# A change to a kernel

A Trainium2 kernel in raw Bass for eight cores. Each change is traced through the code before it is run; then its result is given, and at the end why.

## The inputs

From the reference program:

~~~python
kernel_name = 'mk_seq_postln_d1_jaxref_1024_1dc81e'
def setup_inputs(seed: int = 0):
    np.random.seed(seed)
    _w = jnp.asarray
    def _L0_attn_setup():
        import jax, jax.numpy as jnp
        import numpy as np
        N_HEADS = 16
        CHUNK = 128
        def _phi(x):
            return jax.nn.elu(x) + 1.0
        key = jax.random.key(seed)
        ks = jax.random.split(key, 5)
        d = 1024
        scale = (2.0 / (d + d)) ** 0.5
        W = lambda k: jax.random.normal(k, (d, d), jnp.float32) * scale
        return {'x': jax.random.normal(ks[0], (4, 4096, d), jnp.float32), 'Wq': W(ks[1]), 'bq': jnp.zeros((d,), jnp.float32), 'Wk': W(ks[2]), 'bk': jnp.zeros((d,), jnp.float32), 'Wv': W(ks[3]), 'bv': jnp.zeros((d,), jnp.float32), 'Wo': W(ks[4]), 'bo': jnp.zeros((d,), jnp.float32)}
    _L0_attn_in = _L0_attn_setup()
    def _L0_ffn_setup():
        import jax, jax.numpy as jnp
        import numpy as np
        TOP_K = 2
        key = jax.random.key(seed)
        k1, k2, k3 = jax.random.split(key, 3)
        B, S, H, E = (4, 2048, 1024, 8)
        x = jax.random.normal(k1, (B, S, H), dtype=jnp.float32)
        gate_w = jax.random.normal(k2, (E, H), dtype=jnp.float32) / np.sqrt(H)
        gate_b = jnp.zeros((E,), dtype=jnp.float32)
        expert_w = jax.random.normal(k3, (E, H, H), dtype=jnp.float32) / np.sqrt(H)
        expert_b = jnp.zeros((E, H), dtype=jnp.float32)
        return {'x': x, 'gate_w': gate_w, 'gate_b': gate_b, 'expert_w': expert_w, 'expert_b': expert_b}
    _L0_ffn_in = _L0_ffn_setup()
    _d = {
        "L0_attn_x": _L0_attn_in["x"],
        "L0_attn_Wq": _L0_attn_in["Wq"],
        "L0_attn_bq": _L0_attn_in["bq"],
        "L0_attn_Wk": _L0_attn_in["Wk"],
        "L0_attn_bk": _L0_attn_in["bk"],
        "L0_attn_Wv": _L0_attn_in["Wv"],
        "L0_attn_bv": _L0_attn_in["bv"],
        "L0_attn_Wo": _L0_attn_in["Wo"],
        "L0_attn_bo": _L0_attn_in["bo"],
        "L0_ffn_gate_w": _L0_ffn_in["gate_w"],
        "L0_ffn_gate_b": _L0_ffn_in["gate_b"],
        "L0_ffn_expert_w": _L0_ffn_in["expert_w"],
        "L0_ffn_expert_b": _L0_ffn_in["expert_b"],
    }
    _x0 = _d["L0_attn_x"]
    _d["L0_attn_x"] = jax.random.normal(jax.random.fold_in(jax.random.key(seed), 1), (8, 4096, 1024), dtype=_x0.dtype)
    del _x0
    return _d
~~~

## The kernel

This version passes the check below.

~~~python
import numpy as np
from contextlib import ExitStack
import concourse.bass as bass
import concourse.mybir as mybir
from concourse.bass_utils import run_bass_kernel_spmd
F32 = mybir.dt.float32
BF16 = mybir.dt.bfloat16
I32 = mybir.dt.int32
U32 = mybir.dt.uint32
AF = mybir.ActivationFunctionType
ALU = mybir.AluOpType
AX = mybir.AxisListType
S = 4096
DM = 1024
NE = 8
KB = 8
NCH = 32
NSC = 8
CAP = 4096
NROW = NE * CAP + 128
NT = 39
NDYN = 31
FW = 1048
F_TOK, F_POS, F_GATE = 1040, 1041, 1043
BW = 1056
OOB = 1 << 20
EPS = 1e-5
W_AT = 16512
ORDER = [0, 1, 2, 4, 5, 6, 3, 7]
C_TRI, C_IOTA, C_B16, C_B32, C_P, C_T1 = 0, 128, 144, 160, 176, 177
C_BQ, C_BK, C_BV, C_GB, C_GW, C_TOK = 178, 186, 194, 202, 210, 274
C_N = 306
class Streams:
    def __init__(self, nc, es):
        self.nc = nc
        self.es = es
        self.q = {k: [] for k in ("PE", "DVE", "ACT", "POOL", "SP")}
        self.sem = {}
        self.seen = {k: {} for k in self.q}
    def _sem(self, name):
        if name not in self.sem:
            self.sem[name] = [self.es.enter_context(self.nc.semaphore(name)), 0]
        return self.sem[name]
    def wait(self, eng, *toks):
        for tok in toks:
            if tok is None or tok[1] <= 0:
                continue
            name, val = tok
            if self.seen[eng].get(name, 0) >= val:
                continue
            self.seen[eng][name] = val
            h = self._sem(name)[0]
            self.q[eng].append(lambda e, h=h, v=val: e.wait_ge(h, v))
    def op(self, eng, fn, inc=None, k=1):
        if inc is None:
            self.q[eng].append(fn)
            return None
        s = self._sem(inc)
        s[1] += k
        h = s[0]
        self.q[eng].append(lambda e, fn=fn, h=h, k=k: fn(e).then_inc(h, k))
        return (inc, s[1])
    def last(self, name):
        return (name, self._sem(name)[1])
def build():
    nc = bass.Bass("TRN2", target_bir_lowering=False)
    ext = lambda n, sh, d=F32: nc.dram_tensor(n, sh, d, kind="ExternalInput").ap()
    dx = ext("x", [S, DM])
    dxt = ext("xt", [NSC, 128, KB, 512])
    dw = [ext(n, [128, KB, DM]) for n in ("wq", "wk", "wv", "wo")]
    dew = ext("ew", [NE, 128, KB, DM])
    deb = ext("eb", [NE, DM])
    dbo = ext("bo", [128, DM])
    dcb = ext("cb", [128, C_N])
    dcc = ext("cc", [128, 256])
    dout = nc.dram_tensor("out", [S, DM], F32, kind="ExternalOutput").ap()
    drm = lambda n, sh, d: nc.dram_tensor(n, sh, d, kind="Internal").ap()
    escr = drm("escr", [NE, 128, KB * DM], BF16)
    xs = drm("xs", [NROW, BW], BF16)
    xfd = drm("xfd", [NROW, FW], F32)
    y2d = drm("y2d", [S, DM], F32)
    es = ExitStack()
    sb = lambda n, sh, d: es.enter_context(nc.sbuf_tensor(n, sh, d))
    W = [sb(f"W{k}", [128, 8 * DM], BF16) for k in range(KB)]
    wcol = lambda m, k, c0, n: W[k][:, m * DM + c0: m * DM + c0 + n]
    xt = [[wcol(4, k, j * 512, 512) for k in range(KB)] for j in range(2)]
    qt = [[wcol(5, f, j * 512, 512) for f in range(KB)] for j in range(2)]
    kt = [[wcol(6, f, j * 512, 512) for f in range(KB)] for j in range(2)]
    msc = [[wcol(7, 2 * j + hf, 0, 1024) for hf in range(2)] for j in range(2)]
    attn = [wcol(7, 4 + j, 0, 1024) for j in range(2)]
    attnT = [wcol(7, 6 + j, 0, 1024) for j in range(2)]
    AR = sb("AR", [128, 18144], F32)
    ar_at = [0]
    def area(n, d=F32):
        per = 1 if d == F32 else 2
        lo = ar_at[0] * per
        ar_at[0] += n // per
        return (AR[:] if d == F32 else AR[:].bitcast(d))[:, lo:lo + n]
    vext_t = area(8320, BF16)
    vext = lambda j, c: vext_t[:, j * 4160 + c * 1040: j * 4160 + (c + 1) * 1040]
    tmp = area(2048)
    x0c = [area(1024) for j in range(2)]
    ktm = [area(1024, BF16) for j in range(2)]
    x1b = [area(BW, BF16) for j in range(3)]
    x1T = [area(1024, BF16) for j in range(2)]
    cbc = area(1024)
    S_b = [area(1040, BF16) for j in range(2)]
    xf = [area(FW) for j in range(4)][::-1]
    padt = xf[3]
    ar_end = ar_at[0]
    ar_at[0] = 0
    NXT, NXF, NY = 6, 8, 4
    xTb = [area(1024, BF16) for j in range(NXT)]
    XF = [area(FW) for j in range(NXF)]
    Y = [area(1024) for j in range(NY)]
    xb = [area(1040, BF16) for j in range(2)]
    assert ar_end == 18144 and ar_at[0] <= ar_end - FW
    S_f = sb("S_f", [128, 520], F32)
    cb = sb("cbs", [128, C_N], F32)
    id_b = sb("id_b", [128, 128], BF16)
    stri_b = sb("stri_b", [128, 128], BF16)
    ones_b = sb("ones_b", [128, 128], BF16)
    gw_b = sb("gw_b", [128, 64], BF16)
    eb16 = sb("eb16", [16, 1024], BF16)
    tok_i = sb("tok_i", [128, 32], I32)
    acc16 = [sb(f"acc16{j}", [128, 16], BF16) for j in range(2)]
    lnst = [sb(f"lnst{j}", [128, 12], F32) for j in range(3)]
    mnv = [sb(f"mnv{j}", [128, 2], F32) for j in range(3)]
    rstd = [sb(f"rstd{j}", [128, 1], F32) for j in range(3)]
    nmr = [sb(f"nmr{j}", [128, 1], F32) for j in range(3)]
    epst = sb("epst", [128, 1], F32)
    nht = sb("nht", [128, 1], F32)
    rden = [sb(f"rden{j}", [128, 16], F32) for j in range(2)]
    lg = [sb(f"lg{j}", [128, 8], F32) for j in range(2)]
    ngm = [sb(f"ngm{j}", [128, 1], F32) for j in range(2)]
    eg = [sb(f"eg{j}", [128, 8], F32) for j in range(2)]
    sg = [sb(f"sg{j}", [128, 1], F32) for j in range(2)]
    rg = [sb(f"rg{j}", [128, 1], F32) for j in range(2)]
    t8 = [sb(f"t8{j}", [128, 8], F32) for j in range(2)]
    ix8 = [sb(f"ix8{j}", [128, 8], U32) for j in range(2)]
    ixf = [sb(f"ixf{j}", [128, 2], F32) for j in range(2)]
    oh = [sb(f"oh{j}", [128, 16], BF16) for j in range(2)]
    pr = [sb(f"pr{j}", [128, 16], F32) for j in range(2)]
    wT = [sb(f"wT{j}", [16, 128], BF16) for j in range(2)]
    st16 = lambda i: S_f[:, i * 16:(i + 1) * 16]
    st16i = lambda i: S_f[:].bitcast(I32)[:, i * 16:(i + 1) * 16]
    nf, cum, le, len_, pp, pidx = [st16(i) for i in range(6)]
    ni, nx, up, pad_i = [st16i(i) for i in range(6, 10)]
    ecol, scol = S_f[:, 160:162], S_f[:, 162:164]
    tab = S_f[:].bitcast(I32)[:, 164:168]
    PS = es.enter_context(nc.psum_tensor("PS", [128, 4096], F32))
    PSB = PS[:].bitcast(BF16)
    bank = lambda b, n=512: PS[:, b * 512: b * 512 + n]
    bankb = lambda b: PSB[:, b * 1024:(b + 1) * 1024]
    Q = Streams(nc, es)
    bfree = {b: [] for b in range(8)}
    ring = [0]
    def take():
        b = 4 + ring[0] % 4
        ring[0] += 1
        Q.wait("PE", *bfree[b])
        return b
    def dma(eng, sem, out, in_):
        return Q.op(eng, lambda e: e.dma_start(out, in_), inc=sem, k=16)
    limits = {}
    def limit(e, n):
        if n not in limits:
            r = e.alloc_register(f"limit{n}")
            e.reg_mov(r, n)
            limits[n] = r
        return limits[n]
    def scatter(sem, out, idx, in_, last):
        return Q.op("POOL", lambda e: e.indirect_dma_start(
            out=out, out_offset=bass.IndirectOffsetOnAxis(ap=idx, axis=0),
            in_=in_, in_offset=None, bounds_check=limit(e, last), oob_is_err=False),
            inc=sem, k=16)
    def gather(sem, out, in_, idx, last):
        return Q.op("POOL", lambda e: e.indirect_dma_start(
            out=out, out_offset=None, in_=in_,
            in_offset=bass.IndirectOffsetOnAxis(ap=idx, axis=0),
            bounds_check=limit(e, last), oob_is_err=False), inc=sem, k=16)
    v_cb = dma("SP", "dcb", cb[:], dcb)
    v_bo = dma("SP", "dbo", cbc, dbo)
    dma("POOL", "dcc", id_b[:], dcc[:, 0:128])
    v_cc = dma("POOL", "dcc", stri_b[:], dcc[:, 128:256])
    first = [None] * KB
    for k in range(KB):
        dma("POOL", f"dq{k}", xt[0][k], dxt[0, :, k, :])
        first[k] = dma("POOL", f"dq{k}", wcol(0, k, 0, DM), dw[0][:, k, :])
    xt_tok = {0: None}
    def load_xt(s, free):
        Q.wait("POOL", *free)
        j = s % 2
        for k in range(KB):
            xt_tok[s] = dma("POOL", f"dxt{j}", xt[j][k], dxt[s, :, k, :])
    load_xt(1, [])
    for k in range(KB):
        wk_tok = dma("POOL", "dk", wcol(1, k, 0, DM), dw[1][:, k, :])
    for k in range(KB):
        wv_tok = dma("POOL", "dv", wcol(2, k, 0, DM), dw[2][:, k, :])
    for k in range(KB):
        wo_tok = dma("POOL", "dwo", wcol(3, k, 0, DM), dw[3][:, k, :])
    dma("POOL", "deb", eb16[0:8, :], deb)
    v_eb = dma("POOL", "deb", eb16[8:16, :], deb)
    Q.op("DVE", lambda e: e.memset(vext_t, 1.0), inc="cdv")
    Q.op("DVE", lambda e: e.memset(S_f[:], 0.0), inc="cdv")
    Q.op("DVE", lambda e: e.memset(S_b[0], 0.0), inc="cdv")
    Q.op("DVE", lambda e: e.memset(S_b[1], 0.0), inc="cdv")
    Q.op("DVE", lambda e: e.memset(ones_b[:], 1.0), inc="cdv")
    Q.op("DVE", lambda e: e.memset(epst[:], EPS), inc="cdv")
    Q.op("DVE", lambda e: e.memset(nht[:], -0.5), inc="cdv")
    def make_pad(tile):
        v0 = Q.op("DVE", lambda e: e.memset(tile, 0.0), inc="cdv")
        Q.wait("DVE", v0)
        Q.op("DVE", lambda e: e.memset(tile.bitcast(I32)[:, 512:513], OOB), inc="cdv")
        return Q.op("DVE", lambda e: e.memset(
            tile.bitcast(I32)[:, F_TOK:F_TOK + 1], OOB), inc="cdv")
    v_pad = make_pad(padt)
    for j in range(3):
        v_pad = Q.op("DVE", lambda e, j=j: e.memset(x1b[j][:, 1024:BW], 0.0), inc="cdv")
        v_pad = Q.op("DVE", lambda e, j=j: e.memset(xf[j][:, 1024:FW], 0.0), inc="cdv")
    Q.wait("DVE", v_cb)
    Q.op("DVE", lambda e: e.tensor_copy(gw_b[:], cb[:, C_GW:C_GW + 64]), inc="cdv")
    Q.op("DVE", lambda e: e.tensor_copy(tok_i[:], cb[:, C_TOK:C_TOK + 32]), inc="cdv")
    v_const = Q.op("DVE", lambda e: e.tensor_copy(
        acc16[0][:], cb[:, C_B32:C_B32 + 16]), inc="cdv")
    v_bvb = Q.op("DVE", lambda e: e.tensor_copy(
        x1b[0][:, 0:1024].rearrange("p (k m) -> p k m", m=128),
        cb[:, C_BV:C_BV + 8].unsqueeze(2).broadcast_to([128, 8, 128])), inc="cdv")
    acc_tok = [v_const, None]
    Q.wait("ACT", v_cb)
    Q.wait("PE", v_const, v_cc)
    Q.wait("ACT", v_const)
    Q.wait("POOL", v_const)
    zb0 = padt.bitcast(BF16)[:, 0:BW]
    ini_tok = [None]
    def init_rows(e_i, after):
        r = slice(e_i * CAP, e_i * CAP + 128)
        Q.wait("SP", v_pad, after)
        dma("SP", "dini", xs[r, :], zb0)
        ini_tok[0] = dma("SP", "dini", xfd[r, :], padt)
        xf_free[3] = [ini_tok[0]]
    qt_tok = [[None] * KB, [None] * KB]
    kt_tok = [[None] * KB, [None] * KB]
    qt_free = [[], []]
    kt_free = [[], []]
    v_tok = [[[None, None] for _ in range(4)] for _ in range(2)]
    v_free = [[[] for _ in range(4)] for _ in range(2)]
    et_free = [None, None]
    et_n = [0]
    unit_done = {}
    def unit_mm(s, u, b, k):
        j = s % 2
        if u < 16:
            m, f = u // 8, u % 8
            lt = wcol(m, k, f * 128, 128)
            rh = xt[j][k]
        else:
            c, hh = (u - 16) // 2, u % 2
            lt = xt[j][k][:, c * 128:(c + 1) * 128]
            rh = wcol(2, k, hh * 512, 512)
        return Q.op("PE", lambda e: e.matmul(bank(b), lt, rh, start=(k == 0),
                                             stop=(k == KB - 1)),
                    inc="cpe" if k == KB - 1 else None)
    def unit_out(s, u, b, vpe):
        j = s % 2
        unit_done[(s, u)] = vpe
        if u < 16:
            m, f = u // 8, u % 8
            dst = (qt, kt)[m][j][f]
            bc = cb[:, (C_BQ, C_BK)[m] + f:(C_BQ, C_BK)[m] + f + 1]
            i = et_n[0] % 2
            et_n[0] += 1
            e1 = tmp[:, i * 1024:i * 1024 + 512]
            e2 = tmp[:, i * 1024 + 512:(i + 1) * 1024]
            Q.wait("ACT", vpe, et_free[i])
            Q.op("ACT", lambda e: e.activation(e1, bank(b), AF.Exp, bias=bc), inc="cac")
            va = Q.op("ACT", lambda e: e.activation(e2, bank(b), AF.Relu, bias=bc),
                      inc="cac")
            bfree[b] = [va]
            Q.wait("DVE", va, *(qt_free, kt_free)[m][j])
            vd = Q.op("DVE", lambda e: e.scalar_tensor_tensor(
                dst, e1, 1.0, e2, ALU.min, ALU.add), inc="cdv")
            et_free[i] = vd
            (qt_tok, kt_tok)[m][j][f] = vd
        else:
            c, hh = (u - 16) // 2, u % 2
            dst = vext(j, c)[:, hh * 520:(hh + 1) * 520].rearrange(
                "p (h w) -> p h w", w=65)[:, :, 0:64]
            Q.wait("ACT", vpe, *v_free[j][c])
            va = Q.op("ACT", lambda e: e.activation(
                dst, bank(b).rearrange("p (h w) -> p h w", w=64), AF.Copy), inc="cac")
            bfree[b] = [va]
            v_tok[j][c][hh] = va
    def unit(s, u):
        b = take()
        Q.wait("PE", xt_tok[s])
        vpe = None
        for k in range(KB):
            vpe = unit_mm(s, u, b, k)
        unit_out(s, u, b, vpe)
    done = [None] * 8
    for k in range(KB):
        Q.wait("PE", first[k])
        for i in range(8):
            done[i] = unit_mm(0, i, i, k)
    for i in range(8):
        unit_out(0, i, i, done[i])
    for s, us, tok in ((1, range(0, 8), xt_tok[1]), (0, range(8, 16), wk_tok),
                       (0, range(16, 18), wv_tok)):
        Q.wait("PE", tok)
        for u in us:
            i = u % 8
            Q.wait("PE", *bfree[i])
            for k in range(KB):
                vpe = unit_mm(s, u, i, k)
            unit_out(s, u, i, vpe)
    Id = id_b[:]
    ktm_tok, ktm_free = [None, None], [None, None]
    msc_tok, msc_free = [[None, None], [None, None]], [None, None]
    attn_tok, attn_free = [None, None], [None, None]
    attnT_tok, attnT_free = [None, None], [None, None]
    sb_tok = {}
    sf_tok = [None, None]
    sb_free = [None, None]
    rden_tok = [None, None]
    x0_set, x0_free = {}, [None, None]
    x0_add = {}
    res_tok, bn_tok, ln_tok, x1b_tok = {}, {}, {}, {}
    xf_free = [[], [], [], []]
    x1b_free = [[], [], []]
    x1T_tok, x1T_free = {}, [None, None]
    gate_tok, oh_tok, fac_tok = {}, {}, {}
    small_free = [[], []]
    pos_tok, meta_tok = {}, {}
    oh_free = [[], []]
    def preset_x0(g):
        Q.wait("SP", x0_free[g % 2], c_tok[0])
        x0_set[g] = dma("SP", f"dc{g % 2}", x0c[g % 2], cbc)
    def add_x0(g):
        Q.wait("POOL", x0_set[g])
        x0_add[g] = Q.op("POOL", lambda e: e.dma_start(
            x0c[g % 2], dx[g * 128:(g + 1) * 128, :], accum_op=ALU.add),
            inc=f"dx{g % 2}", k=16)
    def stage_kt(g):
        p, c, j = (g // 4) % 2, g % 4, g % 2
        b = take()
        vpe = None
        for f in range(KB):
            Q.wait("PE", kt_tok[p][f])
            vpe = Q.op("PE", lambda e, f=f: e.transpose(
                bankb(b)[:, f * 128:(f + 1) * 128],
                kt[p][f][:, c * 128:(c + 1) * 128], Id),
                inc="cpe" if f == KB - 1 else None)
        Q.wait("DVE", vpe, ktm_free[j])
        ktm_tok[j] = Q.op("DVE", lambda e: e.tensor_copy(ktm[j], bankb(b)), inc="cdv")
        bfree[b] = [ktm_tok[j]]
    def stage_scores(g):
        p, c, j = (g // 4) % 2, g % 4, g % 2
        done = [None, None]
        for hf in range(2):
            Q.wait("PE", *bfree[2 * hf], *bfree[2 * hf + 1])
            for jj in range(4):
                f = hf * 4 + jj
                Q.wait("PE", qt_tok[p][f], kt_tok[p][f])
                for par in range(2):
                    r = slice(par * 64, par * 64 + 64)
                    cc = slice(c * 128, (c + 1) * 128)
                    o = PS[:, (2 * hf + par) * 512 + jj * 128:
                           (2 * hf + par) * 512 + (jj + 1) * 128]
                    done[hf] = Q.op("PE", lambda e, o=o, r=r, cc=cc, f=f: e.matmul(
                        o, kt[p][f][r, cc], qt[p][f][r, cc], start=True, stop=True),
                        inc="cpe" if (jj, par) == (3, 1) else None)
        for hf in range(2):
            Q.wait("DVE", done[hf], msc_free[j])
            msc_tok[j][hf] = Q.op("DVE", lambda e, hf=hf: e.tensor_tensor(
                msc[j][hf].rearrange("p (h w) -> p h w", w=128),
                PS[:, hf * 1024:(hf + 1) * 1024].rearrange("p (h w) -> p h w", w=128),
                cb[:, C_TRI:C_TRI + 128].unsqueeze(1).broadcast_to([128, 8, 128]),
                ALU.mult), inc="cdv")
            bfree[2 * hf] = bfree[2 * hf + 1] = [msc_tok[j][hf]]
        if c == 3:
            kt_free[p] = [done[1]]
    def stage_numden(g):
        p, c, j = (g // 4) % 2, g % 4, g % 2
        Sb = S_b[(g + 1) % 2]
        vx = vext(p, c)
        if g > 0:
            Q.wait("PE", *sb_tok[g - 1])
        vnd = None
        for hf in range(2):
            Q.wait("PE", msc_tok[j][hf], *v_tok[p][c])
            Q.wait("PE", *bfree[2 * hf], *bfree[2 * hf + 1])
            for jj in range(4):
                f = hf * 4 + jj
                col = (2 * hf + jj // 2) * 512 + (jj % 2) * 130
                qp = qt[p][f][:, c * 128:(c + 1) * 128]
                Q.op("PE", lambda e, col=col, qp=qp, f=f: e.matmul(
                    PS[:, col:col + 130], qp, Sb[:, f * 130:(f + 1) * 130],
                    start=True, stop=False))
                for par in range(2):
                    h = 2 * f + par
                    mc = par * 512 + jj * 128
                    vnd = Q.op("PE", lambda e, col=col, par=par, h=h, mc=mc, hf=hf: e.matmul(
                        PS[:, col + par * 65: col + par * 65 + 65],
                        msc[j][hf][:, mc:mc + 128], vx[:, h * 65:(h + 1) * 65],
                        start=False, stop=(par == 1)),
                        inc="cpe" if (hf, jj, par) == (1, 3, 1) else None)
        msc_free[j] = vnd
        sb_free[(g + 1) % 2] = vnd
        if c == 3:
            qt_free[p] = [vnd]
        num = PS[:, 0:2048].rearrange("p (b w) -> p b w", w=512)[:, :, 0:260].rearrange(
            "p b (h w) -> p b h w", w=65)
        Q.wait("DVE", vnd, rden_tok[j])
        vr = Q.op("DVE", lambda e: e.reciprocal(
            rden[j][:].rearrange("p (b h w) -> p b h w", h=4, w=1),
            num[:, :, :, 64:65]), inc="cdv")
        Q.wait("DVE", vr, attn_free[j])
        vd = Q.op("DVE", lambda e: e.tensor_tensor(
            attn[j].rearrange("p (b h w) -> p b h w", h=4, w=64),
            num[:, :, :, 0:64],
            rden[j][:].rearrange("p (b h w) -> p b h w", h=4, w=1).broadcast_to(
                [128, 4, 4, 64]), ALU.mult), inc="cdv")
        attn_tok[j] = vd
        for b in range(4):
            bfree[b] = [vd]
    def stage_state(g):
        p, c, j = (g // 4) % 2, g % 4, g % 2
        vx = vext(p, c)
        Q.wait("PE", ktm_tok[j], *v_tok[p][c])
        vpe = None
        for hf in range(2):
            b = take()
            for jj in range(4):
                for par in range(2):
                    h = hf * 8 + 2 * jj + par
                    vpe = Q.op("PE", lambda e, b=b, jj=jj, par=par, h=h: e.matmul(
                        PS[par * 64:par * 64 + 64, b * 512 + jj * 65: b * 512 + jj * 65 + 65],
                        ktm[j][:, h * 64:(h + 1) * 64], vx[:, h * 65:(h + 1) * 65],
                        start=True, stop=True),
                        inc="cpe" if (jj, par) == (3, 1) else None)
            sl = slice(hf * 260, hf * 260 + 260)
            Q.wait("DVE", vpe, sf_tok[hf], *(sb_tok[g - 1] if g > 0 else []))
            sf_tok[hf] = Q.op("DVE", lambda e, b=b, sl=sl: e.tensor_tensor(
                S_f[:, sl], bank(b, 260), S_f[:, sl], ALU.add), inc="cdv")
            bfree[b] = [sf_tok[hf]]
        ktm_free[j] = vpe
        v_free[p][c] = [vpe]
        out = []
        for par in range(2):
            r = slice(par * 64, par * 64 + 64)
            Q.wait("ACT", *sf_tok, sb_free[j])
            out.append(Q.op("ACT", lambda e, r=r, par=par: e.activation(
                S_b[j][r, :].rearrange("p (f w) -> p f w", w=130)[:, :, par * 65:par * 65 + 65],
                S_f[r, :].rearrange("p (f w) -> p f w", w=65), AF.Copy), inc="cac"))
        sb_tok[g] = out
    def stage_attnT(g):
        j = g % 2
        b = take()
        Q.wait("PE", attn_tok[j])
        vpe = None
        for f in range(KB):
            vpe = Q.op("PE", lambda e, f=f: e.transpose(
                bankb(b)[:, f * 128:(f + 1) * 128],
                attn[j][:, f * 128:(f + 1) * 128], Id),
                inc="cpe" if f == KB - 1 else None)
        attn_free[j] = vpe
        Q.wait("ACT", vpe, attnT_free[j])
        attnT_tok[j] = Q.op("ACT", lambda e: e.activation(attnT[j], bankb(b), AF.Copy),
                            inc="cac")
        bfree[b] = [attnT_tok[j]]
    def stage_oproj(g):
        j, x, y = g % 2, g % 4, g % 3
        Q.wait("PE", attnT_tok[j], wo_tok)
        vb = None
        for hh in range(2):
            b = take()
            vpe = None
            for k in range(KB):
                vpe = Q.op("PE", lambda e, b=b, k=k, hh=hh: e.matmul(
                    bank(b), attnT[j][:, k * 128:(k + 1) * 128],
                    wcol(3, k, hh * 512, 512),
                    start=(k == 0), stop=(k == KB - 1)),
                    inc="cpe" if k == KB - 1 else None)
            sl = slice(hh * 512, (hh + 1) * 512)
            Q.wait("DVE", vpe, x0_add[g], *xf_free[x])
            vr = Q.op("DVE", lambda e, b=b, sl=sl: e.tensor_tensor(
                xf[x][:, sl], bank(b), x0c[j][:, sl], ALU.add), inc="cdv")
            bfree[b] = [vr]
            Q.wait("DVE", vr)
            vb = Q.op("DVE", lambda e, sl=sl, hh=hh: e.bn_stats(
                lnst[y][:, hh * 6:(hh + 1) * 6], xf[x][:, sl]), inc="cdv")
            x0_free[j] = vr
        attnT_free[j] = vpe
        Q.wait("DVE", vb)
        va = Q.op("DVE", lambda e: e.bn_aggr(mnv[y][:], lnst[y][:]), inc="cdv")
        Q.wait("POOL", va)
        ve = Q.op("POOL", lambda e: e.tensor_tensor(
            rstd[y][:], mnv[y][:, 1:2], epst[:], ALU.add), inc="cpl")
        Q.wait("POOL", ve)
        vp = Q.op("POOL", lambda e: e.tensor_tensor(
            rstd[y][:], rstd[y][:], nht[:], ALU.pow), inc="cpl")
        Q.wait("POOL", vp)
        res_tok[g] = Q.op("POOL", lambda e: e.tensor_scalar(
            nmr[y][:], mnv[y][:, 0:1], rstd[y][:, 0:1], -1.0, ALU.mult, op1=ALU.mult),
            inc="cpl")
    def stage_ln(g):
        x, y, z = g % 4, g % 3, g % 3
        val = xf[x][:, 0:1024]
        Q.wait("ACT", res_tok[g], *x1b_free[z])
        x1b_tok[g] = Q.op("ACT", lambda e: e.activation(
            x1b[z][:, 0:1024], val, AF.Identity, bias=nmr[y][:, 0:1],
            scale=rstd[y][:, 0:1]), inc="cac")
        Q.wait("ACT", x1b_tok[g])
        ln_tok[g] = Q.op("ACT", lambda e: e.activation(
            val, val, AF.Identity, bias=nmr[y][:, 0:1], scale=rstd[y][:, 0:1]),
            inc="cac")
    def stage_x1T(g):
        x, j = g % 3, g % 2
        b = take()
        Q.wait("PE", x1b_tok[g])
        vpe = None
        for f in range(KB):
            vpe = Q.op("PE", lambda e, f=f: e.transpose(
                bankb(b)[:, f * 128:(f + 1) * 128],
                x1b[x][:, f * 128:(f + 1) * 128], Id),
                inc="cpe" if f == KB - 1 else None)
        x1b_free[x] = [vpe]
        Q.wait("ACT", vpe, x1T_free[j])
        x1T_tok[g] = Q.op("ACT", lambda e: e.activation(x1T[j], bankb(b), AF.Copy),
                          inc="cac")
        bfree[b] = [x1T_tok[g]]
    def stage_gate(g):
        j = g % 2
        b = take()
        Q.wait("PE", x1T_tok[g])
        vpe = None
        for k in range(KB):
            vpe = Q.op("PE", lambda e, k=k: e.matmul(
                bank(b, 8), x1T[j][:, k * 128:(k + 1) * 128],
                gw_b[:, k * 8:(k + 1) * 8], start=(k == 0), stop=(k == KB - 1)),
                inc="cpe" if k == KB - 1 else None)
        x1T_free[j] = vpe
        Q.wait("DVE", vpe, *small_free[j])
        vl = Q.op("DVE", lambda e: e.tensor_tensor(
            lg[j][:], bank(b, 8), cb[:, C_GB:C_GB + 8], ALU.add), inc="cdv")
        bfree[b] = [vl]
        Q.wait("DVE", vl)
        vm = Q.op("DVE", lambda e: e.reduce_max(ngm[j][:], lg[j][:], AX.X, negate=True),
                  inc="cdv")
        Q.wait("ACT", vm)
        gate_tok[g] = Q.op("ACT", lambda e: e.activation(
            eg[j][:], lg[j][:], AF.Exp, bias=ngm[j][:, 0:1], accum_out=sg[j][:]),
            inc="cac")
    def stage_top2(g):
        j, x = g % 2, g % 4
        Q.wait("DVE", gate_tok[g])
        vr = Q.op("DVE", lambda e: e.reciprocal(rg[j][:], sg[j][:]), inc="cdv")
        vt = Q.op("DVE", lambda e: e.max(t8[j][:], eg[j][:]), inc="cdv")
        Q.wait("DVE", vr, vt)
        vi = Q.op("DVE", lambda e: e.max_index(ix8[j][:], t8[j][:], eg[j][:]), inc="cdv")
        vg = Q.op("DVE", lambda e: e.tensor_scalar(
            xf[x][:, F_GATE:F_GATE + 2], t8[j][:, 0:2], rg[j][:, 0:1], None, ALU.mult),
            inc="cdv")
        Q.wait("DVE", vi)
        vf = Q.op("DVE", lambda e: e.tensor_copy(ixf[j][:], ix8[j][:, 0:2]), inc="cdv")
        Q.wait("DVE", vf, *oh_free[j])
        vo = Q.op("DVE", lambda e: e.tensor_tensor(
            oh[j][:].rearrange("p (l e) -> p l e", e=8),
            cb[:, C_IOTA:C_IOTA + 16].rearrange("p (l e) -> p l e", e=8),
            ixf[j][:].unsqueeze(2).broadcast_to([128, 2, 8]), ALU.is_equal), inc="cdv")
        oh_tok[g] = vo
        Q.wait("DVE", vo)
        fac_tok[g] = Q.op("DVE", lambda e: e.tensor_tensor(
            xf[x][:, 1024:1040].rearrange("p (l e) -> p l e", e=8),
            oh[j][:].rearrange("p (l e) -> p l e", e=8),
            t8[j][:, 0:2].unsqueeze(2).broadcast_to([128, 2, 8]), ALU.mult), inc="cdv")
        small_free[j] = [fac_tok[g], vg]
    def stage_rank(g):
        j, x = g % 2, g % 4
        b = take()
        Q.wait("PE", oh_tok[g], acc_tok[j])
        Q.op("PE", lambda e: e.matmul(bank(b, 16), stri_b[:], oh[j][:],
                                      start=True, stop=False))
        vpe = Q.op("PE", lambda e: e.matmul(bank(b, 16), ones_b[:], acc16[j][:],
                                            start=False, stop=True), inc="cpe")
        Q.wait("DVE", acc_tok[j], oh_tok[g], acc_free[1 - j])
        acc_tok[1 - j] = Q.op("DVE", lambda e: e.tensor_tensor(
            acc16[1 - j][:], acc16[j][:], oh[j][:], ALU.add), inc="cdv")
        acc_free[j] = vpe
        Q.wait("DVE", vpe, meta_tok[g])
        vp = Q.op("DVE", lambda e: e.tensor_tensor(
            pr[j][:], bank(b, 16), oh[j][:], ALU.mult), inc="cdv")
        bfree[b] = [vp]
        oh_free[j] = [vpe]
        Q.wait("DVE", vp)
        vq = Q.op("DVE", lambda e: e.tensor_reduce(
            ixf[j][:], pr[j][:].rearrange("p (l e) -> p l e", e=8), AX.X, ALU.add),
            inc="cdv")
        Q.wait("DVE", vq)
        pos_tok[g] = Q.op("DVE", lambda e: e.tensor_copy(
            xf[x].bitcast(I32)[:, F_POS:F_POS + 2], ixf[j][:]), inc="cdv")
    def stage_meta(g):
        x, z = g % 4, g % 3
        Q.wait("POOL", *xf_free[x])
        Q.op("POOL", lambda e: e.tensor_copy(
            xf[x].bitcast(I32)[:, F_TOK:F_TOK + 1], tok_i[:, g:g + 1]), inc="cpl")
        Q.wait("POOL", *x1b_free[z])
        meta_tok[g] = Q.op("POOL", lambda e: e.tensor_copy(
            x1b[z].bitcast(I32)[:, 512:513], tok_i[:, g:g + 1]), inc="cpl")
    def stage_scatter(g):
        x, z = g % 4, g % 3
        xi = xf[x].bitcast(I32)
        Q.wait("POOL", ini_tok[0], pos_tok[g], x1b_tok[g], meta_tok[g])
        v1 = scatter(f"dsb{z}", xs, xi[:, F_POS + 1:F_POS + 2], x1b[z], NE * CAP - 1)
        Q.wait("POOL", ln_tok[g], fac_tok[g])
        v2 = scatter(f"dsf{x}", xfd, xi[:, F_POS:F_POS + 1], xf[x], NE * CAP - 1)
        x1b_free[z] = x1b_free[z] + [v1]
        xf_free[x] = [v1, v2]
    acc_free = [None, None]
    cast_n = [0]
    def cast_expert(n):
        for _ in range(n):
            i = cast_n[0]
            if i >= NE * KB:
                return
            cast_n[0] += 1
            e_i, k = i // KB, i % KB
            dma("POOL", "des", escr[e_i, :, k * 1024:(k + 1) * 1024], dew[e_i, :, k, :])
    c_tok = [None]
    def make_c():
        Q.wait("PE", v_bvb, wo_tok)
        Q.wait("DVE", v_bo)
        vd = None
        for hh in range(2):
            b = take()
            for k in range(KB):
                vpe = Q.op("PE", lambda e, b=b, k=k, hh=hh: e.matmul(
                    bank(b), x1b[0][:, k * 128:(k + 1) * 128],
                    wcol(3, k, hh * 512, 512),
                    start=(k == 0), stop=(k == KB - 1)),
                    inc="cpe" if k == KB - 1 else None)
            sl = slice(hh * 512, (hh + 1) * 512)
            Q.wait("DVE", vpe)
            vd = Q.op("DVE", lambda e, b=b, sl=sl: e.tensor_tensor(
                cbc[:, sl], bank(b), cbc[:, sl], ALU.add), inc="cdv")
            bfree[b] = [vd]
        x1b_free[0] = [vpe]
        c_tok[0] = vd
    def units_of(g):
        s, c = g // 4, g % 4
        out = [(s, 18 + 2 * c), (s, 19 + 2 * c)] if c < 3 else []
        if s + 1 < NSC:
            out += ([(s + 1, 4 * c + i) for i in range(4)] if s else
                    [(s + 1, 8 + 2 * c + i) for i in range(2)])
            if c == 3:
                out += [(s + 1, 16), (s + 1, 17)]
        return out
    w_tok = {}
    def load_w(e_i, c0=0, n=DM):
        for k in range(KB):
            w_tok[e_i] = dma("SP", f"dw{e_i}", wcol(e_i, k, c0, n),
                             escr[e_i, :, k * DM + c0:k * DM + c0 + n])
    def load_experts(g):
        pe = Q.last("cpe")
        if g == NCH - 5:
            Q.wait("SP", Q.last("des"), pe)
            load_w(0)
        if g == NCH - 4:
            load_w(1)
        if g == NCH - 3:
            for e_i in (4, 5, 6):
                load_w(e_i, 0, 512)
        if g == NCH - 2:
            Q.wait("SP", unit_done[(NSC - 1, 23)])
            load_w(2)
            load_w(4, 512, 512)
        if g == NCH - 1:
            Q.wait("SP", sb_free[NCH % 2])
            for e_i in (5, 6):
                load_w(e_i, 512, 512)
        if g == NCH:
            Q.wait("SP", attnT_free[(NCH - 1) % 2])
            for e_i in (3, 7):
                load_w(e_i)
    for g in range(NCH + 3):
        s, c = g // 4, g % 4
        on = lambda n: 0 <= g - n < NCH
        units = iter(units_of(g) if on(0) else [])
        def nxt():
            for su in units:
                unit(*su)
                return
        late = g >= NCH - 4
        if on(1) and g >= NCH:
            stage_attnT(g - 1)
        if on(2):
            stage_ln(g - 2)
            stage_meta(g - 2)
        if on(3):
            stage_top2(g - 3)
        if on(1) and g >= NCH:
            stage_oproj(g - 1)
        if on(0):
            stage_kt(g)
            stage_scores(g)
        if g < 2:
            for e_i in range(5 * g, min(5 * g + 5, NE + 1)):
                init_rows(e_i, msc_tok[g % 2][1])
        if not late:
            nxt()
            if on(3):
                stage_rank(g - 3)
        if on(1) and g < NCH:
            stage_attnT(g - 1)
        nxt()
        if late:
            nxt()
        if on(2):
            stage_x1T(g - 2)
        if on(3):
            if late:
                stage_rank(g - 3)
            stage_scatter(g - 3)
        if on(0) and g > 0:
            add_x0(g)
        if on(0):
            stage_numden(g)
        nxt()
        if on(0) and g < NCH - 1:
            stage_state(g)
        if on(1) and g < NCH:
            stage_oproj(g - 1)
        if g == 0:
            make_c()
        nxt()
        if on(2):
            stage_gate(g - 2)
        nxt()
        nxt()
        if on(0) and c == 2 and s + 2 < NSC:
            load_xt(s + 2, [unit_done[(s, 23)]])
        if g == 0:
            preset_x0(0)
            add_x0(0)
        if g + 1 < NCH:
            preset_x0(g + 1)
        if on(0) and g >= 2:
            cast_expert(3)
        load_experts(g)
    assert cast_n[0] == NE * KB
    b = take()
    Q.wait("PE", acc_tok[NCH % 2])
    vt = Q.op("PE", lambda e: e.matmul(bank(b, 16), ones_b[:], acc16[NCH % 2][:],
                                       start=True, stop=True), inc="cpe")
    def dve(fn, *toks):
        Q.wait("DVE", *toks)
        return Q.op("DVE", fn, inc="cdv")
    Q.wait("DVE", *sb_tok[NCH - 2])
    P1 = cb[:, C_P:C_P + 1]
    B16 = cb[:, C_B16:C_B16 + 16]
    v3 = lambda t_: t_.rearrange("p (l e) -> p l e", e=8)
    v = dve(lambda e: e.tensor_tensor(nf, bank(b, 16), B16, ALU.subtract), vt)
    bfree[b] = [v]
    v_nf = v
    v = dve(lambda e: e.tensor_scalar(ni, nf, 1.0, -1.0, ALU.max, op1=ALU.add), v)
    v = dve(lambda e: e.tensor_scalar(nx, ni, 7, None, ALU.arith_shift_right), v)
    v_nx = v
    v = dve(lambda e: e.tensor_copy(v3(cum)[:, :, 0:1], v3(nx)[:, :, 0:1]), v)
    for i in range(1, 8):
        v = dve(lambda e, i=i: e.tensor_tensor(
            v3(cum)[:, :, i:i + 1], v3(cum)[:, :, i - 1:i], v3(nx)[:, :, i:i + 1],
            ALU.add), v)
    v = dve(lambda e: e.tensor_scalar(le, cum, P1, None, ALU.is_le), v)
    v1 = dve(lambda e: e.tensor_reduce(ecol, v3(le), AX.X, ALU.add), v)
    v = dve(lambda e: e.tensor_tensor(len_, le, nx, ALU.mult), v)
    v = dve(lambda e: e.tensor_reduce(scol, v3(len_), AX.X, ALU.add), v)
    v = dve(lambda e: e.tensor_scalar(
        scol, scol, -128.0, cb[:, C_T1:C_T1 + 1], ALU.mult, op1=ALU.add), v)
    v = dve(lambda e: e.scalar_tensor_tensor(
        scol, ecol, float(CAP), scol, ALU.mult, ALU.add), v, v1)
    dve(lambda e: e.tensor_scalar(tab[:, 0:2], scol, float(NE * CAP), None, ALU.min), v)
    v_tab = dve(lambda e: e.tensor_scalar(
        tab[:, 2:4], ecol, 7.0, float(DM), ALU.min, op1=ALU.mult), v1)
    v = dve(lambda e: e.tensor_scalar(up, nf, 127.0, None, ALU.add), v_nf)
    v = dve(lambda e: e.tensor_scalar(
        up, up, 7, 7, ALU.arith_shift_right, op1=ALU.logical_shift_left), v)
    v1 = dve(lambda e: e.tensor_scalar(pp, nf, P1, None, ALU.add), v_nf)
    v = dve(lambda e: e.tensor_tensor(pidx, pp, up, ALU.is_ge), v, v1)
    v1 = dve(lambda e: e.tensor_tensor(pp, pp, B16, ALU.add), v)
    v = dve(lambda e: e.scalar_tensor_tensor(
        pidx, nf, 128.0, pidx, ALU.is_lt, ALU.add), v)
    v_pi = dve(lambda e: e.scalar_tensor_tensor(
        pad_i, pidx, float(OOB), pp, ALU.mult, ALU.add), v, v1)
    Q.wait("DVE", *xf_free[0])
    v_pad = make_pad(xf[0])
    Q.wait("POOL", v_pi, v_pad)
    zb = xf[0].bitcast(BF16)[:, 0:BW]
    for e_i in range(NE):
        v_padn = scatter("dpn", xs, pad_i[:, 8 + e_i:9 + e_i], zb, NE * CAP - 1)
    tk = [ix8[j][:].bitcast(I32)[:, i:i + 1] for j in range(2) for i in range(3)]
    for name in ("dsb0", "dsb1", "dsb2", "dini"):
        Q.wait("SP", Q.last(name))
    for name in ("dsf0", "dsf1", "dsf2", "dsf3"):
        Q.wait("ACT", Q.last(name))
    Q.wait("ACT", Q.last("cpe"), Q.last("cpl"), Q.last("cdv"))
    fA = [Q.last(n) for n in ("dsf0", "dsf1", "dsf2", "dsf3", "cac", "cdv", "cpl")]
    xT_free = [[] for _ in range(NXT)]
    pair_free = {i: bfree[2 * i] + bfree[2 * i + 1] for i in range(4)}
    names = [0]
    def value(e, ap, top):
        names[0] += 1
        r = e.alloc_register(f"v{names[0]}")
        e.reg_load(r, ap)
        return e.snap(r, donate=True, min_val=0, max_val=top)
    def drop(e, exprs):
        vals = e.get_value_cache()
        for x in exprs:
            e.free_register(vals.lookup(x).val)
    def at_row(e, t, col, width, size, fn, start=0):
        if t < 8:
            r = ORDER[t] * CAP
            return fn(slice(r, r + 128))
        v = value(e, tab[t - 8:t - 7, col:col + 1], NE * CAP)
        ins = fn(bass.ds(v, 128))
        x = v * width + start if start else v * width
        drop(e, [x * size, x] + ([v * width] if start else []) + [v])
        return ins
    ring_of = lambda t, lst: (t if lst else t + NT) % NXT
    xT_tok = {}
    def expert_mm(t, lst, pi):
        i = ring_of(t, lst)
        Q.wait("PE", *pair_free[pi])
        Q.wait("PE", xT_tok[(t, lst)])
        if lst == 1:
            if t < 8:
                Q.wait("PE", w_tok[ORDER[t]])
        else:
            Q.wait("PE", wT_tok[t])
        if t >= 8:
            Q.wait("PE", v_tab)
        def run(e):
            v = None
            if t >= 8:
                v = value(e, tab[t - 8:t - 7, 2 + lst:3 + lst], 7 * DM)
            mm = None
            for hh in range(0 if lst else 2):
                e.matmul(bank(2 * pi + hh), wT[t % 2][:], eb16[:, hh * 512:hh * 512 + 512],
                         start=True, stop=False)
            for c in range(16):
                k, hh = c // 2, c % 2
                w = (wcol(ORDER[t], k, hh * 512, 512) if t < 8 else
                     W[k][:, bass.ds(v + hh * 512 if hh else v, 512)])
                mm = e.matmul(bank(2 * pi + hh), xTb[i][:, k * 128:(k + 1) * 128], w,
                              start=(lst == 1 and k == 0), stop=(k == KB - 1))
                if t >= 8:
                    x = v + 512 if hh else v
                    drop(e, [x * 2 + (W_AT + k * 16384)])
            if t >= 8:
                drop(e, [(v + 512) * 2, v + 512, v * 2, v])
            return mm
        vpe = Q.op("PE", run, inc="cpe")
        xT_free[i] = [vpe]
        return vpe
    y2_tok = [None] * NY
    tk_tok, tk_free = {}, [[] for _ in tk]
    def load_second(t):
        i = ring_of(t, 1)
        Q.wait("SP", *xT_free[i])
        if t >= 8:
            Q.wait("SP", v_tab, v_padn)
        xT_tok[(t, 1)] = Q.op("SP", lambda e: at_row(
            e, t, 1, BW, 2, lambda rows: e.dma_start_transpose(
                xTb[i].rearrange("p (k m) -> p k m", m=128), xs[rows, 0:1024])),
            inc=f"dT{i}", k=16)
        n = t % len(tk)
        Q.wait("SP", *tk_free[n])
        tk_tok[t] = Q.op("SP", lambda e: at_row(
            e, t, 1, BW // 2, 4, lambda rows: e.dma_start(
                tk[n], xs.bitcast(I32)[rows, 512:513],
                allow_slow_non_contiguous=True), 512), inc=f"dtk{n}", k=16)
    xf_tok, xf_out = {}, [None] * NXF
    def load_first(t):
        i = t % NXF
        Q.wait("SP", *fA, xf_out[i])
        if t >= 8:
            Q.wait("SP", v_tab, v_padf)
        xf_tok[t] = Q.op("SP", lambda e: at_row(
            e, t, 0, FW, 4, lambda rows: e.dma_start(XF[i], xfd[rows, :])),
            inc=f"df{i}", k=16)
    AHEAD, AHEADF = 5, 6
    for t in range(AHEAD):
        load_second(t)
    for t in range(NT):
        if t + AHEAD < NT:
            load_second(t + AHEAD)
        elif t + AHEAD - NT < AHEADF:
            load_first(t + AHEAD - NT)
        pi, i = t % 4, t % NY
        vpe = expert_mm(t, 1, pi)
        Q.wait("ACT", vpe, y2_tok[i])
        va = Q.op("ACT", lambda e, pi=pi, i=i: e.activation(
            Y[i], PS[:, pi * 1024:(pi + 1) * 1024], AF.Copy), inc="cac")
        pair_free[pi] = [va]
        Q.wait("POOL", va, tk_tok[t])
        y2_tok[i] = scatter(f"dy{i}", y2d, tk[t % len(tk)], Y[i], S - 1)
        tk_free[t % len(tk)] = [y2_tok[i]]
        if 4 <= t < 4 + NE:
            v_padf = scatter("dpf", xfd, pad_i[:, t - 4:t - 3], xf[0], NE * CAP - 1)
    for t in range(AHEAD, AHEADF):
        load_first(t)
    g_tok, g_free = {}, [None] * NY
    Q.wait("POOL", *y2_tok)
    xb_tok, xb_free = {}, [None, None]
    wT_tok = {}
    tb_free = pair_free[3]
    def gather_y2(t):
        i = t % NY
        Q.wait("POOL", xf_tok[t], g_free[i])
        g_tok[t] = gather(f"dg{i}", Y[i], y2d,
                          XF[t % NXF].bitcast(I32)[:, F_TOK:F_TOK + 1], S - 1)
    def cast_first(t):
        j = t % 2
        Q.wait("ACT", xf_tok[t], xb_free[j])
        xb_tok[t] = Q.op("ACT", lambda e: e.activation(
            xb[j], XF[t % NXF][:, 0:1040], AF.Copy), inc="cac")
    def turn_first(t):
        nonlocal tb_free
        j, i = t % 2, ring_of(t, 0)
        Q.wait("PE", xb_tok[t], *tb_free)
        Q.op("PE", lambda e: e.transpose(bankb(7)[0:16, 0:128], xb[j][:, 1024:1040], Id))
        for k in range(KB):
            vpe = Q.op("PE", lambda e, k=k: e.transpose(
                bankb(6)[:, k * 128:(k + 1) * 128], xb[j][:, k * 128:(k + 1) * 128], Id),
                inc="cpe" if k == KB - 1 else None)
        xb_free[j] = vpe
        Q.wait("ACT", vpe, *xT_free[i])
        xT_tok[(t, 0)] = Q.op("ACT", lambda e: e.activation(
            xTb[i], bankb(6), AF.Copy), inc="cac")
        Q.wait("DVE", vpe, *xT_free[ring_of(t - 2, 0)])
        wT_tok[t] = Q.op("DVE", lambda e: e.tensor_copy(
            wT[j][:], bankb(7)[0:16, 0:128]), inc="cdv")
        tb_free = [xT_tok[(t, 0)], wT_tok[t]]
    def put_out(t, vo):
        i = t % NXF
        Q.wait("POOL", vo)
        xf_out[i] = scatter(f"do{i}", dout, XF[i].bitcast(I32)[:, F_TOK:F_TOK + 1],
                            XF[i][:, 0:1024], S - 1)
    st_free = [None] * 3
    Q.wait("PE", v_eb)
    for t in range(3):
        gather_y2(t)
    cast_first(0)
    cast_first(1)
    turn_first(0)
    vn = None
    for t in range(NT + 1):
        if t + AHEADF < NT:
            load_first(t + AHEADF)
        if t + 3 < NT:
            gather_y2(t + 3)
        if t + 1 < NT:
            turn_first(t + 1)
        if t + 2 < NT:
            cast_first(t + 2)
        if t > 0:
            x, val = (t - 1) % 3, XF[(t - 1) % NXF][:, 0:1024]
            Q.wait("ACT", vn)
            vo = Q.op("ACT", lambda e, x=x, val=val: e.activation(
                val, val, AF.Identity, bias=nmr[x][:, 0:1], scale=rstd[x][:, 0:1]),
                inc="cac")
            st_free[x] = vo
            put_out(t - 1, vo)
        if t == NT:
            break
        pi, i, j, x = t % 3, t % NXF, t % NY, t % 3
        val = XF[i][:, 0:1024]
        vpe = expert_mm(t, 0, pi)
        Q.wait("DVE", g_tok[t], xf_tok[t], xb_tok[t])
        v1 = Q.op("DVE", lambda e, i=i, j=j, val=val: e.scalar_tensor_tensor(
            val, Y[j], XF[i][:, F_GATE + 1:F_GATE + 2], val, ALU.mult, ALU.add), inc="cdv")
        g_free[j] = v1
        Q.wait("DVE", vpe, v1)
        v2 = Q.op("DVE", lambda e, i=i, pi=pi, val=val: e.scalar_tensor_tensor(
            val, PS[:, pi * 1024:(pi + 1) * 1024], XF[i][:, F_GATE:F_GATE + 1], val,
            ALU.mult, ALU.add), inc="cdv")
        pair_free[pi] = [v2]
        Q.wait("DVE", v2, st_free[x])
        for hh in range(2):
            vb = Q.op("DVE", lambda e, i=i, x=x, hh=hh: e.bn_stats(
                lnst[x][:, hh * 6:(hh + 1) * 6], XF[i][:, hh * 512:(hh + 1) * 512]),
                inc="cdv")
        Q.wait("DVE", vb)
        va = Q.op("DVE", lambda e, x=x: e.bn_aggr(mnv[x][:], lnst[x][:]), inc="cdv")
        Q.wait("POOL", va, st_free[x])
        ve = Q.op("POOL", lambda e, x=x: e.tensor_tensor(
            rstd[x][:], mnv[x][:, 1:2], epst[:], ALU.add), inc="cpl")
        Q.wait("POOL", ve)
        vr = Q.op("POOL", lambda e, x=x: e.tensor_tensor(
            rstd[x][:], rstd[x][:], nht[:], ALU.pow), inc="cpl")
        Q.wait("POOL", vr)
        vn = Q.op("POOL", lambda e, x=x: e.tensor_scalar(
            nmr[x][:], mnv[x][:, 0:1], rstd[x][:, 0:1], -1.0, ALU.mult, op1=ALU.mult),
            inc="cpl")
    for i in range(NXF):
        Q.wait("POOL", Q.last(f"do{i}"))
    with nc.Block() as block:
        @block.tensor
        def _(eng):
            for f in Q.q["PE"]:
                f(eng)
        @block.vector
        def _(eng):
            for f in Q.q["DVE"]:
                f(eng)
        @block.scalar
        def _(eng):
            for f in Q.q["ACT"]:
                f(eng)
        @block.gpsimd
        def _(eng):
            for f in Q.q["POOL"]:
                f(eng)
        @block.sync
        def _(eng):
            for f in Q.q["SP"]:
                f(eng)
    es.close()
    return nc
def _prep_shared(inputs):
    f = np.float32
    a = lambda n: np.asarray(inputs[n], f)
    blk = lambda w: np.ascontiguousarray(w.T.reshape(KB, 128, DM).transpose(1, 0, 2))
    ew = a("L0_ffn_expert_w")
    cb = np.zeros((128, C_N), f)
    p = np.arange(128)
    cb[:, C_TRI:C_TRI + 128] = np.triu(np.ones((128, 128)))
    cb[:, C_IOTA:C_IOTA + 16] = np.tile(np.arange(8), 2)
    cb[:, C_B16:C_B16 + 16] = np.tile(np.arange(8) * CAP, 2)
    cb[:, C_B32:C_B32 + 16] = np.tile(np.arange(8) * (CAP // 128), 2)
    cb[:, C_P] = p
    cb[:, C_T1] = 128 * (p + 1)
    cb[:, C_BQ:C_BQ + 8] = a("L0_attn_bq").reshape(KB, 128).T
    cb[:, C_BK:C_BK + 8] = a("L0_attn_bk").reshape(KB, 128).T
    cb[:, C_BV:C_BV + 8] = a("L0_attn_bv").reshape(KB, 128).T
    cb[:, C_GB:C_GB + 8] = a("L0_ffn_gate_b")[None, :]
    cb[:, C_GW:C_GW + 64] = a("L0_ffn_gate_w").T.reshape(KB, 128, NE).transpose(
        1, 0, 2).reshape(128, 64)
    cb[:, C_TOK:C_TOK + 32] = np.arange(S).reshape(32, 128).T
    return {
        "wq": blk(a("L0_attn_Wq")), "wk": blk(a("L0_attn_Wk")),
        "wv": blk(a("L0_attn_Wv")), "wo": blk(a("L0_attn_Wo")),
        "ew": np.stack([blk(ew[i]) for i in range(NE)]),
        "eb": np.ascontiguousarray(a("L0_ffn_expert_b")),
        "bo": np.ascontiguousarray(np.broadcast_to(a("L0_attn_bo"), (128, DM))),
        "cb": cb,
        "cc": np.concatenate([np.eye(128, dtype=f),
                              np.triu(np.ones((128, 128), f), 1)], axis=1),
    }
def kernel(**inputs):
    x = np.asarray(inputs["L0_attn_x"], np.float32)
    sh = _prep_shared(inputs)
    nc = build()
    in_maps = []
    for i in range(8):
        m = dict(sh)
        m["x"] = np.ascontiguousarray(x[i])
        m["xt"] = np.ascontiguousarray(
            x[i].T.reshape(KB, 128, NSC, 512).transpose(2, 1, 0, 3))
        in_maps.append(m)
    res = run_bass_kernel_spmd(nc, in_maps, core_ids=list(range(8)))
    return np.stack([res.results[i]["out"] for i in range(8)], axis=0)
~~~

## The check

Each version is built for the chip and then run in the instruction-level simulator with its race detector on. The run must end, and the outputs must be finite and agree with the reference within bounds. A version can fail by a data race, a semaphore race, a deadlock, NaN or inf, wrong values, a read of memory that it has not written, or a refusal by the build. The simulator fills memory that was never written with NaN and refuses most reads of bytes that still belong to an earlier tile.

## Change 1, to the kernel above

~~~diff
--- before.py
+++ after.py
@@ -663,13 +663,13 @@
             w_tok[e_i] = dma("SP", f"dw{e_i}", wcol(e_i, k, c0, n),
                              escr[e_i, :, k * DM + c0:k * DM + c0 + n])
     def load_experts(g):
-        pe = Q.last("cpe")
+        if g == NCH - 6:
+            Q.wait("SP", Q.last("des"), unit_done[(NSC - 1, 7)])
+            load_w(0)
         if g == NCH - 5:
-            Q.wait("SP", Q.last("des"), pe)
-            load_w(0)
+            Q.wait("SP", unit_done[(NSC - 1, 15)], Q.last("cpe"))
+            load_w(1)
         if g == NCH - 4:
-            load_w(1)
-        if g == NCH - 3:
             for e_i in (4, 5, 6):
                 load_w(e_i, 0, 512)
         if g == NCH - 2:
@@ -680,10 +680,6 @@
             Q.wait("SP", sb_free[NCH % 2])
             for e_i in (5, 6):
                 load_w(e_i, 512, 512)
-        if g == NCH:
-            Q.wait("SP", attnT_free[(NCH - 1) % 2])
-            for e_i in (3, 7):
-                load_w(e_i)
     for g in range(NCH + 3):
         s, c = g // 4, g % 4
         on = lambda n: 0 <= g - n < NCH
@@ -802,9 +798,6 @@
     tk = [ix8[j][:].bitcast(I32)[:, i:i + 1] for j in range(2) for i in range(3)]
     for name in ("dsb0", "dsb1", "dsb2", "dini"):
         Q.wait("SP", Q.last(name))
-    for name in ("dsf0", "dsf1", "dsf2", "dsf3"):
-        Q.wait("ACT", Q.last(name))
-    Q.wait("ACT", Q.last("cpe"), Q.last("cpl"), Q.last("cdv"))
     fA = [Q.last(n) for n in ("dsf0", "dsf1", "dsf2", "dsf3", "cac", "cdv", "cpl")]
     xT_free = [[] for _ in range(NXT)]
     pair_free = {i: bfree[2 * i] + bfree[2 * i + 1] for i in range(4)}
@@ -889,16 +882,22 @@
         xf_tok[t] = Q.op("SP", lambda e: at_row(
             e, t, 0, FW, 4, lambda rows: e.dma_start(XF[i], xfd[rows, :])),
             inc=f"df{i}", k=16)
-    AHEAD, AHEADF = 5, 6
+    AHEAD, AHEADF = 6, 6
+    Q.wait("SP", attnT_free[(NCH - 1) % 2], pos_tok[NCH - 1])
     for t in range(AHEAD):
         load_second(t)
+    for e_i in (3, 7):
+        load_w(e_i)
+    for name in ("dsf0", "dsf1", "dsf2", "dsf3"):
+        Q.wait("ACT", Q.last(name))
+    Q.wait("ACT", Q.last("cpe"), Q.last("cpl"), Q.last("cdv"))
     for t in range(NT):
+        pi, i = t % 4, t % NY
+        vpe = expert_mm(t, 1, pi)
         if t + AHEAD < NT:
             load_second(t + AHEAD)
-        elif t + AHEAD - NT < AHEADF:
-            load_first(t + AHEAD - NT)
-        pi, i = t % 4, t % NY
-        vpe = expert_mm(t, 1, pi)
+        if t >= 12 and t % 4 == 0 and (t - 12) // 4 < AHEADF:
+            load_first((t - 12) // 4)
         Q.wait("ACT", vpe, y2_tok[i])
         va = Q.op("ACT", lambda e, pi=pi, i=i: e.activation(
             Y[i], PS[:, pi * 1024:(pi + 1) * 1024], AF.Copy), inc="cac")
@@ -906,10 +905,9 @@
         Q.wait("POOL", va, tk_tok[t])
         y2_tok[i] = scatter(f"dy{i}", y2d, tk[t % len(tk)], Y[i], S - 1)
         tk_free[t % len(tk)] = [y2_tok[i]]
-        if 4 <= t < 4 + NE:
-            v_padf = scatter("dpf", xfd, pad_i[:, t - 4:t - 3], xf[0], NE * CAP - 1)
-    for t in range(AHEAD, AHEADF):
-        load_first(t)
+        if t >= 10 and t % 3 == 1 and (t - 10) // 3 < NE:
+            e_i = (t - 10) // 3
+            v_padf = scatter("dpf", xfd, pad_i[:, e_i:e_i + 1], xf[0], NE * CAP - 1)
     g_tok, g_free = {}, [None] * NY
     Q.wait("POOL", *y2_tok)
     xb_tok, xb_free = {}, [None, None]
~~~

### Trace

1. The hunks in order.
 - `load_experts`: W0 load moves to g=26 behind `unit_done[(7,7)]`. W1 moves to g=27 behind `unit_done[(7,15)]` and `Q.last("cpe")`. The low halves of slots 4, 5, 6 move to g=28. The g=NCH load of slots 3 and 7 is removed.
 - ACT waits on `dsf*`, `cpe`, `cpl`, `cdv` move below the first `load_second` calls.
 - AHEAD becomes 6 (NXT=6). SP waits on `attnT_free[1]` and `pos_tok[31]`. Slots 3 and 7 load after six `load_second`.
 - In the first expert loop, `expert_mm` is issued before `load_second(t+6)`; `load_first` runs at t=12,16,...,32.
 - The `dpf` scatters run at t=10,13,...,31, and the trailing `load_first` loop is gone.

2. Is the escr cast complete at g=26? `cast_expert(3)` runs for g>=2, before `load_experts(g)`. Through g=22 that is 21 calls, 63 tiles; g=23 issues the 64th. At g=26 `Q.last("des")` is 64*16=1024, the final value, so every cast has landed. That closes the escr read.

3. Does W0 at g=26 overwrite Wq columns in use? `wcol(0,...)` is read by units u<8. `units_of(g)` for s=6 gives (7, 4c+i): g=24 units 0-3, g=25 units 4-7. `nxt()` call sites in a trip with g<28: after kt/scores, after attnT, after `stage_state`, after oproj, and two after gate, six in all. g=24 has 2+4=6 units; g=25 has 6. So (7,7) is queued at g=25 and `unit_done[(7,7)]` exists at g=26. PE matmuls complete in program order per the Trainium skill's TensorE page, so this covers all earlier Wq reads.

4. W1 at g=27: Wk is read by units 8-15. g=26 takes (6,22),(6,23),(7,8..11), six. g=27 has c=3: (7,12..15),(7,16),(7,17), six. All are issued before `load_experts(27)`, so `unit_done[(7,15)]` exists, and `Q.last("cpe")` covers it as well.

5. Slots 4,5,6 low halves at g=28: `wcol(4,k,0,512)` is xt[0], columns 4096..4607; qt[0] is slot 5 low; kt[0] is slot 6 low. Their last use is super-chunk s=6 (j=0), g=24..27. xt[0] is used by units (6,*), whose last is (6,23), in g=26. qt[0] is read by scores and numden of g=27, kt[0] by `stage_kt(27)` and `stage_scores(27)`. The SP wait in force is `Q.last("cpe")` taken at the end of g=27. Does the last numden(27) matmul carry an inc? Yes, at (1,3,1), before that point. Super-chunk 7 uses j=1, the high halves. Are there pending writers to these halves? `load_xt(8)` does not exist. qt[0] DVE writes precede their PE readers. That closes.
 Is that cpe wait actually emitted? `Q.wait` skips a positive token only when seen>=value, so a larger value is queued; fine.

6. g=30: `Q.wait("SP", unit_done[(7,23)])`. Units at s=7: g=28 (18,19), g=29 (20,21), g=30 (22,23), issued within g=30 before `load_experts`. W2 (Wv) and xt[1] high are free after that. g=31: `sb_free[0]` comes from numden(31), since (31+1)%2=0, and covers qt[1] and kt[1] reads. `stage_state` is not run at g=31; ktm lies in AR. This part is as before.

7. Slots 3 and 7. Slot 3 holds Wo, last read by `stage_oproj(31)`. Slot 7 holds msc, attn, attnT. `attnT_free[1]` is set in oproj(31), executed at g=32 since `on(1) and g>=NCH`. It is the final vpe of oproj(31), a cpe value. `attn[1]` read by attnT(31) precedes it, as do the msc reads. ACT writes attnT before oproj. So the wait before the loop covers the later loads of 3 and 7, with SP issuing in order. `w_tok[3]` and `w_tok[7]` are set before the loop reads them.

8. The AR overlay for `load_second`. xTb[i] starts at AR fp32 word 0, each 512 words: six occupy 0..3071. The first layout: vext takes 0..4159 (8320/2). So xTb[0..5] overlap vext only, and AHEAD=6 adds xTb[5], 2560..3071, still vext. Last vext readers: numden(31) on PE, ordered through `sb_free[0]` and `attnT_free`. Last writers: ACT V units of s=7, read by PE afterwards. vext j=0 was read by state(27), earlier in PE order. Closed.

9. tk buffers: ix8[j] columns 0,1,2 with n=t%6. AHEAD=6 now uses all six before the loop. ix8 is written by DVE `max_index` in `stage_top2` and read by the `ixf` copy; top2(31) runs at g=34. The new wait is `pos_tok[31]`, issued by `stage_rank(31)` at g=34 on DVE after top2(31), and `vq` and `vp` depend on `vo`, which waited on the ixf copy `vf`. The cdv token order: are DVE increments monotone? The skill calls DVE strict FIFO, so `pos_tok[31]` at value N means all N increments happened. ix8 is not used by the tail calculations. Closed.

10. xs row readiness. SP waits `dsb0..2`, `dini` precede `load_second`. Static t<8 reads ORDER[t]*CAP rows 0..127, where scatters and init wrote. Does a `dpn` pad scatter touch those rows? pad_i marks OOB when nf>=128 and p past... : pidx = (pp>=up) + (nf<128). For nf<128 it is nonzero, so it goes OOB. So the first tile is never padded. That leaves t>=8, gated by `v_padn`; `load_second(8)` waits it.

11. Transposing DMAs and plain loads: transposes all come from SP, one stream, so the skill's two-stream corruption rule is not met.

12. Ring of xTb with AHEAD=6. At trip t, `expert_mm(t,1)` sets `xT_free[t%6]=[vpe]`, then `load_second(t+6)` into the same slot waits that. The swapped order makes it correct. tk: n=(t+6)%6=t%6; `tk_free[n]` must be the scatter of t. But `load_second(t+6)` is called after `expert_mm` and before `tk_free[t%6] = [y2_tok[i]]` at the end of trip t. At t=0, `tk_free[0]` is `[]`; `load_second(6)` writes tk[0] with no wait on scatter 0, which reads tk[0] as its index. Does anything else order it? SP waits on `xT_free[0]`, the PE matmul of t=0 only. Scatter 0 waits ACT's copy after that matmul, so it is certainly later than the matmul. Also `tk_tok` is indexed by t: scatter(0) waits `tk_tok[0]`, dtk0>=16.

13. Follow the schedule. SP after matmul 0: transpose of tile 6 into xTb[0], then DMA of 128 four-byte elements into tk[0], inc `dtk0` to 32. Meanwhile ACT copies 1024 columns, then POOL scatter 0 reads tk[0]. No wait orders the two: SP's wait list includes nothing from ACT after the pool scatter. At t=1, SP waits matmul 1. For t=6: `tk_free[0]` is scatter 0's token, so `load_second(12)` waits scatter 0 but not scatter 6. The write of tk[n] for t+6 races the read by scatter t for every t from 0 to 32.
 The semaphore side: scatter t's wait on `dtk` is >=16(t//6+1) while the next DMA on the same semaphore can already be in flight. Only one DMA at a time per semaphore was guaranteed before. `load_second(6)` increments dtk0 while POOL's wait for 16 may be pending: SP never waited for dtk0 or for any consumer of it. So the wait >=16 by POOL can be met by mixed increments of tile 0 and tile 6. In the passing code AHEAD=5 with `load_second(t+5)` before mm(t) used the slot of t-1, whose tk_free had been set. Which complaint comes first is a question: dtk0's first DMA was issued long before matmul 0, before the slot 3 and 7 loads, but nothing orders it formally.

14. The remaining items. `load_first` at t=12: XF starts at word 3072; XF[0] 3072..4119, within vext; XF[1] to 5167 reaches tmp. `fA` waits cover dsf, cac, cdv, cpl; x0c DMA use completes before cdv adds. XF[0..5] ends at 9359. Y occupies words from 11456; `fA` does not matter there. t<8 loads need no v_padf, and `load_first(8)` comes after all dpf scatters (the last at t=31, 8 of them). xf[0] ends AR and survives. Y writes by ACT sit behind the relocated ACT waits. In the second phase, `turn_first` uses ring (t+39)%6 and `xT_free`, whose last entries are set by the t loop; these close.

15. Weighing. The core finding is the tk slot being refilled ahead of its scatter. The unordered accesses are a DMA write to ix8 and the indirect DMA index read, and this is on every trip. A semaphore complaint on `dtk0` is a possible second form, since the missing wait also leaves the increments of tile 6 unordered with POOL's wait on tile 0. The memory race is the more direct one: even with dtk0 at 16 long before, the write of tk[0] precedes or overlaps scatter 0's read. The values would be wrong too, but the detector is expected to stop first with a data race.

Verdict before the run: it fails with a data race (chance of passing: 4 in 100).

### Result

The version failed with a data race.

~~~text
RaceCondition: Single-core race (core 0)
WRITE(ix80) without proper synchronization with prior op READ(ix80) that updates dy0 to 16, but this WRITE only waited on dy0 >= 0. The current op is SDMA packets on HWDGE queue of SP (qSPDynamicHW) engines 0,1,2,3,4,5,6,7,8,9,10,11,12,13,14,15 (#153 on engine 0).
Prior Instruction I-14535 :  PL DMACopy out=[dt.float32@y2d_set:[[1024, 4096], [1, 1024]]] in=[dt.float32@AR_set+11456:[[18144, 128], [1, 1024]], dt.int32@ix80_set:[[8, 128], [1, 1]], R[Pool_limit4095]] queue=qPoolDynamic mode=Copy oob_is_err=False cce_op=AluOpType.bypass single_packet=False ant_dge_precooked=False  update:S[dy0]+=16
Current Instruction I-15262 :  SP DMACopy out=[dt.int32@ix80_set:[[8, 128], [1, 1]]] in=[dt.int32@xs_set+6488576:[[528, 128], [1, 1]]] queue=qSPDynamicHW mode=Copy oob_is_err=True cce_op=AluOpType.bypass single_packet=False ant_dge_precooked=True  update:S[dtk0]+=16
~~~

## Trying a fix

Steps 12 and 13 found this. The READ(ix80) is scatter 0, raising dy0 to 16; the WRITE is tile 6's `dtk0` load: source offset 6488576 is 12288 * 528 + 512, row ORDER[6] * CAP. SP waited for dy0 >= 0 because `tk_free[0]` was empty. AHEAD = 6 equals `len(tk)`; eight slots restore the distance.

~~~diff
--- before.py
+++ after.py
@@ -796,5 +796,5 @@
     for e_i in range(NE):
         v_padn = scatter("dpn", xs, pad_i[:, 8 + e_i:9 + e_i], zb, NE * CAP - 1)
-    tk = [ix8[j][:].bitcast(I32)[:, i:i + 1] for j in range(2) for i in range(3)]
+    tk = [ix8[j][:].bitcast(I32)[:, i:i + 1] for j in range(2) for i in range(4)]
     for name in ("dsb0", "dsb1", "dsb2", "dini"):
         Q.wait("SP", Q.last(name))
~~~

With eight slots, `load_second(t + 6)` refills the slot of tile t - 2, whose scatter token is already in `tk_free`. That wait also orders the next `dtk` increment after POOL's wait. Column 3 lies inside the eight columns of `ix8`, and `pos_tok[NCH - 1]` covers its last use. Two semaphores are added. The remaining risk is a hidden fault in the earlier weight loads or in `load_first` beside the `dpf` scatters; their rows and waits appear sound. Chance of passing: 88 in 100.

The patched version passed the check.

The pass bears the cause out, and the patch cures it: a refill of a used column now waits for a scatter whose token is recorded. All six tiles of look-ahead stay, at the price of two semaphores; no line of the change is undone. In "the slot of tile t - 2", trips 0 and 1 are the exception: they fill columns that no tile has used. The weight loads and the moved `dpf` scatters were not tested alone, and the patched version was not run on a chip.

## Why change 1 failed

A refill must be ordered after its reader's completion when the two are issued on different queues, as here; the rule comes from the code and the message. Before the change, each trip t from 1 to 33 refilled column (t-1) % 6, whose scatter token had been recorded one trip earlier; trip 0 filled column 5 for the first time. A chip has the hazard too: the load is issued on SP's queue and the scatter on POOL's, and without a wait on a completion semaphore nothing orders the two, so scatter 0 could take tile 6's tokens and write Y to wrong rows (not run).

The trace in hindsight. The forecast before the first run was right. Steps 12 and 13 decided it: `tk_free[0]` is empty at `load_second(6)`, and the race holds for trips 0 to 32.

Step 3 is false in "after `stage_state`": that `nxt()` follows `stage_numden` and precedes `stage_state`; the count of six stands. Step 15 is false in "the write of tk[0] precedes or overlaps scatter 0's read": it may also follow it, since they are unordered. Its "The values would be wrong too" is likewise only possible. Its "this is on every trip" is false as well: trips 33 to 38 refill no index column. Step 13's "whose tk_free had been set", said of the passing code, does not hold for trip 0, which needed no token because no tile had used its column.

The result settles which complaint comes first, the memory race. The failing run did not settle the `dtk0` doubt; the patched version lacks it, since a refill of a used column waits for the scatter that waited on that column's semaphore.

To carry over. When a prefetch distance, a slot count or the place of a refill changes, check for every buffer filled by that call that the refill is ordered, directly or through other waits, after the slot's last reader; where a recorded token gives that order, as here, it must be recorded before the refill is traced; a matmul token for one buffer does not cover an index read by a later scatter.
